# A change to a kernel

A Trainium2 kernel in raw Bass. Each change is traced through the code before it is run; then its result is given, and at the end why.

## The inputs

From the reference program:

~~~python
kernel_name = 'mk_flamingo_gated_d4_seqx_r8_bd17b5'
~~~

The reference program's inputs, by name, type and shape:

~~~text
x: float32 [32, 128, 128]
ctx_1024: float32 [32, 77, 128]
mask_BxSxS2_if1: int32 [32, 128, 77]
g_xattn: float32 [4]
g_ffn: float32 [4]
L0_xattn_W: float32 [128, 256]
L0_xattn_b: float32 [128]
L0_ffn_w_gate: float32 [384, 128]
L0_ffn_w_up: float32 [384, 128]
L0_ffn_w_down: float32 [128, 384]
L1_xattn_in_proj_weight: float32 [384, 128]
L1_xattn_in_proj_bias: float32 [384]
L1_xattn_out_w: float32 [128, 128]
L1_xattn_out_b: float32 [128]
L1_ffn_Wp: float32 [128, 128]
L1_ffn_sim_matrix: float32 [8, 128]
L1_ffn_temperature: float32 []
L1_ffn_W1: float32 [8, 128, 512]
L1_ffn_b1: float32 [8, 512]
L1_ffn_W2: float32 [8, 512, 128]
L1_ffn_b2: float32 [8, 128]
L2_xattn_Wq: float32 [128, 128]
L2_xattn_Wkv: float32 [128, 256]
L2_xattn_Wproj: float32 [128, 128]
L2_xattn_q_gamma: float32 [8]
L2_xattn_k_gamma: float32 [8]
L2_ffn_W1: float32 [128, 512]
L2_ffn_b1: float32 [512]
L2_ffn_quantum_phases: float32 [512]
L2_ffn_quantum_weights_real: float32 [512]
L2_ffn_quantum_weights_imag: float32 [512]
L2_ffn_W2: float32 [512, 128]
L2_ffn_b2: float32 [128]
L3_xattn_Wq: float32 [128, 128]
L3_xattn_Wk: float32 [128, 128]
L3_xattn_Wv: float32 [128, 128]
L3_xattn_Wo: float32 [128, 128]
L3_xattn_bo: float32 [128]
L3_ffn_gate_w: float32 [16, 128]
L3_ffn_Wg: float32 [16, 512, 128]
L3_ffn_Wu: float32 [16, 512, 128]
L3_ffn_Wd: float32 [16, 128, 512]
L3_ffn_Sg: float32 [256, 128]
L3_ffn_Su: float32 [256, 128]
L3_ffn_Sd: float32 [128, 256]
~~~

## The kernel

This version passes the check below. Parts that the changes do not touch are left out, as marked.

~~~python
from contextlib import ExitStack
import concourse.bass as bass
from concourse import mybir
F32 = mybir.dt.float32
BF16 = mybir.dt.bfloat16
I32 = mybir.dt.int32
ALU = mybir.AluOpType
ACT = mybir.ActivationFunctionType
X = mybir.AxisListType.X
RMAX = bass.bass_isa.ReduceOp.max
P = 128
D = 128
NT = 32
KEYS = 77
HEADS = 16
HD = D // HEADS
GROUPS = 4
HG = HEADS // GROUPS
NTOK = NT * P
BLK = 512
NBLK = NTOK // BLK
TB = BLK // P
MAGIC = 12582912.0
# ... lines 24 to 29 left out
class Sems:
    def __init__(self, nc, ctx, stage):
        self.nc, self.stage, self.made = nc, stage, []
        ctx.callback(self.clear)
    def one(self, name):
        self.made.append(self.nc.alloc_semaphore(f"{self.stage}_{name}"))
        return self.made[-1]
    def two(self, name):
        return [self.one(f"{name}{p}") for p in range(2)]
# ... lines 39 to 41 left out
class Chain:
    def __init__(self, eng, sem):
        self.eng, self.sem, self.n = eng, sem, 0
    def __call__(self, ins):
        ins.then_inc(self.sem, 1)
        self.n += 1
        self.eng.wait_ge(self.sem, self.n)
def constants(nc, t, d):
    with ExitStack() as ctx:
# ... lines 51 to 54 left out
        block = ctx.enter_context(nc.Block())
        @block.sync
        def _(sp):
            sp.dma_start(t["x"][:], d["x"]).then_inc(loads, 16)
            sp.dma_start(t["ctxT"][:], d["ctxT"]).then_inc(loads, 16)
            sp.dma_start(t["graw"][:, 0:4], d["g_xattn"].partition_broadcast(P)).then_inc(loads, 16)
            sp.dma_start(t["graw"][:, 4:8], d["g_ffn"].partition_broadcast(P)).then_inc(loads, 16)
            sp.wait_ge(loads, 64)
        @block.gpsimd
        def _(pool):
# ... lines 65 to 71 left out
            step(pool.affine_select(out=t["headmask"][:], in_=t["headmask"][:], compare_op=ALU.is_ge, fill=0.0,
                                    base=0, pattern=[[-HD, HEADS]], channel_multiplier=1))
            step(pool.affine_select(out=t["headmask"][:], in_=t["headmask"][:], compare_op=ALU.is_ge, fill=0.0,
                                    base=HD - 1, pattern=[[HD, HEADS]], channel_multiplier=-1))
# ... lines 76 to 81 left out
            step(pool.memset(t["minus_half"][:], -0.5))
            step(pool.memset(t["plus_half"][:], 0.5))
# ... lines 84 to 89 stand in the diff
            sc.activation(t["gate"][:], t["graw"][:], ACT.Tanh).then_inc(gates, 1)
def layernorm(nc, t, stage, row_any=None):
    with ExitStack() as ctx:
        s = Sems(nc, ctx, stage)
        steps, centred, squared, var_ready, rstd_ready, scaled, turned, kept = (
            s.one("steps"), s.one("centred"), s.one("squared"), s.one("var_ready"), s.one("rstd_ready"),
            s.two("scaled"), s.two("turned"), s.two("kept"))
        ps = t["ps"]
        small = t["small"]
        mean, var, rstd = small[:, 0:NT], small[:, NT:2 * NT], small[:, 2 * NT:3 * NT]
        x3 = t["x"][:].rearrange("p (n d) -> p n d", d=D)
        xc3 = t["xc"][:].rearrange("p (n d) -> p n d", d=D)
        wide = lambda a: a.unsqueeze(2).broadcast_to([P, NT, D])
        block = ctx.enter_context(nc.Block())
# ... lines 104 to 124 left out
        def _(pool):
            pool.wait_ge(var_ready, 1)
            pool.tensor_tensor(rstd, var, t["minus_half"][:, 0:NT], ALU.pow).then_inc(rstd_ready, 1)
        @block.tensor
        def _(pe):
            with pe.Fori(0, NBLK // 2) as j:
                for p in range(2):
                    pe.wait_ge(scaled[p], j + 1)
                    pe.wait_ge(kept[p], j)
                    for i in range(TB):
                        ins = pe.transpose(ps[:, p, i * P:i * P + P], t["stage"][p][:, i * P:i * P + P], t["ident"][:])
                    ins.then_inc(turned[p], 1)
        @block.scalar
        def _(sc):
            sc.wait_ge(centred, 1)
            sc.activation(t["xnT"][:], t["xc"][:], ACT.Square).then_inc(squared, 1)
            sc.wait_ge(rstd_ready, 1)
            with sc.Fori(0, NBLK // 2) as j:
                for p in range(2):
                    sc.wait_ge(turned[p], j + 1)
                    sc.activation(t["xnT"][:, bass.ds((2 * j + p) * BLK, BLK)], ps[:, p, :], ACT.Copy).then_inc(kept[p], 1)
# ... lines 146 to 150 left out
        ps = t["ps"]
        w = t["wstat"]
        block = ctx.enter_context(nc.Block())
        @block.sync
        def _(sp):
            sp.dma_start(w[:, 0:256], d["l0_WT"]).then_inc(loads, 16)
            sp.dma_start(t["row"][:, 0:D], d["l0_b"]).then_inc(loads, 16)
# ... lines 158 to 165 left out
                    v.tensor_scalar(t["stage"][p][:, 0:P], t["small"][:, bass.ds(2 * j + p, 1)].broadcast_to([P, P]),
                                    1.0 / KEYS, None, ALU.mult).then_inc(mean_ready[p], 1)
                    v.tensor_copy(t["stage"][p][:, P:2 * P], t["xnT"][:, bass.ds((2 * j + p) * P, P)]).then_inc(feat[p], 1)
# ... lines 169 to 171 left out
                    v.scalar_tensor_tensor(xb, ps[:, p, 0:D], t["gate"][:, 0:1], xb, ALU.mult, ALU.add).then_inc(residual[p], 1)
# ... lines 173 to 186 left out
        came, read, steps = s.two("came"), s.two("read"), s.one("steps")
        block = ctx.enter_context(nc.Block())
        n = 8
        @block.sync
        def _(sp):
            for c in range(NT // n):
                if c >= 2:
                    sp.wait_ge(read[c % 2], c // 2)
                sp.dma_start(t["maski"][c % 2][:], d["mask"][:, c * n * KEYS:(c + 1) * n * KEYS]).then_inc(came[c % 2], 16)
        @block.vector
        def _(v):
            step = Chain(v, steps)
            for c in range(NT // n):
                v.wait_ge(came[c % 2], 16 * (c // 2 + 1))
                nz = t["maskf"][:, 0:n * KEYS]
                v.tensor_scalar(nz, t["maski"][c % 2][:], 0.0, None, ALU.not_equal).then_inc(read[c % 2], 1)
                v.wait_ge(read[c % 2], c // 2 + 1)
                step(v.tensor_reduce(t["row_any"][:, c * n:c * n + n], nz.rearrange("p (n k) -> p n k", k=KEYS), X, ALU.max))
# ... lines 205 to 209 left out
        loads, made, squared, means, rooted, inverted, normed = (
            s.one("loads"), s.one("made"), s.one("squared"), s.one("means"), s.one("rooted"), s.one("inverted"), s.one("normed"))
        ps, w = t["ps"], t["wstat"]
# ... lines 213 to 215 left out
        block = ctx.enter_context(nc.Block())
        @block.sync
        def _(sp):
            sp.dma_start(w[:, 0:256], d[f"{layer}_W"][:, 0:256]).then_inc(loads, 16)
            sp.dma_start(t["cols"][:, 0:2], d[f"{layer}_gamma"]).then_inc(loads, 16)
# ... lines 221 to 230 left out
        def _(sc):
            for src, dst, wt, gamma, n, blocks, before in parts:
                with sc.Fori(0, blocks) as j:
                    sc.wait_ge(made, before + j + 1)
                    sc.activation(sq[:, 0:n], ps[:, 0, 0:n], ACT.Square).then_inc(squared, 1)
                    sc.wait_ge(means, before + j + 1)
                    sc.activation(root[:, 0:n], ps[:, 1, 0:n], ACT.Sqrt, bias=t["eps"][:]).then_inc(rooted, 1)
# ... lines 238 to 247 left out
def attention(nc, t, d, layer, gate_at, bias_qk=False, bias_v=False, bias_out=False, ready_qk=False, masked=False):
    with ExitStack() as ctx:
# ... lines 250 to 261 left out
        ps = t["ps"]
        w = t["wstat"]
        VB = ps[0:KEYS, 1, 128:128 + D]
# ... lines 265 to 270 left out
        def at(n):
            return n // 2, n % 2
        def run(eng, project, score, weigh, output=None):
# ... lines 274 to 292 left out
        block = ctx.enter_context(nc.Block())
# ... lines 294 to 322 left out
                pool.tensor_copy(t["stage"][p][:, 0:KEYS], tile_cols(t["ctxT"], j, p, KEYS)).then_inc(ctx_staged[p], 1)
# ... lines 324 to 455 left out
                v.scalar_tensor_tensor(xb, OUT, t["gate"][:, gate_at:gate_at + 1], xb, ALU.mult, ALU.add).then_inc(residual[p], 1)
# ... lines 457 to 461 left out
    C = 3
# ... lines 463 to 468 left out
        loads, steps, own_max, all_max, wq_ready, w_turned, w_kept, x_ready = (
            s.one("loads"), s.one("steps"), s.one("own_max"), s.one("all_max"), s.one("wq_ready"), s.one("w_turned"),
            s.one("w_kept"), s.one("x_ready"))
# ... lines 472 to 474 left out
        down_made, down_kept, turned, residual = s.two("down_made"), s.two("down_kept"), s.two("turned"), s.two("residual")
        ps = t["ps"]
        def sb(name, shape):
            return ctx.enter_context(nc.sbuf_tensor("l0f_" + name, shape, F32))
        up, gate = sb("up", [P, C * NTOK]), sb("gate", [P, C * NTOK])
# ... lines 480 to 484 left out
        block = ctx.enter_context(nc.Block())
        @block.sync
        def _(sp):
            sp.dma_start(wraw[:], d["l0f_W"]).then_inc(loads, 16)
# ... lines 489 to 543 left out
                    v.scalar_tensor_tensor(xb, ps[:, 2 + p, :], t["gate"][:, gate_at:gate_at + 1], xb, ALU.mult, ALU.add).then_inc(residual[p], 1)
        @block.gpsimd
        def _(pool):
            for k in range(5):
                pool.wait_ge(own_max, {0: 1, 1: 3, 2: 3, 3: 4, 4: 5}[k])
                pool.partition_all_reduce(qs[:, 4 * k + 1:4 * k + 2], qs[:, 4 * k:4 * k + 1], P, RMAX).then_inc(all_max, 1)
# ... lines 550 to 600 left out
def experts(nc, t, d, stage, E, C, kind, gate_at=None, weight=None, bias1=False, bias2=False):
    nin = 2 if kind == "glu" else 1
    width = (nin + 1) * C * P + (C if bias1 else 0)
    NQ = 2 if E > 1 else 1
    with ExitStack() as ctx:
        s = Sems(nc, ctx, stage)
        came, used = [s.one(f"came{q}") for q in range(NQ)], [s.one(f"used{q}") for q in range(NQ)]
        made, acted, h_step = s.two("made"), s.two("acted"), s.two("h_step")
        h_ready, down_made, residual = s.two("h_ready"), s.two("down_made"), s.two("residual")
        ps = t["ps"]
        def sb(name, shape):
            return ctx.enter_context(nc.sbuf_tensor(f"{stage}_sb_{name}", shape, F32))
        wb = [sb(f"w{q}", [P, width]) for q in range(NQ)]
        b2 = [sb(f"b2{q}", [1, D]) for q in range(NQ)]
        spare = sb("spare", [1, 1])
        h = [sb(f"h{p}", [P, C, BLK]) for p in range(2)]
        ga = [sb(f"ga{p}", [P, BLK]) for p in range(2)]
        sn = [sb(f"sn{p}", [P, BLK]) for p in range(2)] if kind == "sine" else None
        block = ctx.enter_context(nc.Block())
        n_in = 16 * (1 + bias2)
        def chunk_free(eng, p, m, c):
            if c >= 2:
                eng.wait_ge(h_ready[p], m * C + c - 1)
            elif p == 1:
                eng.wait_ge(h_ready[0], m * C + C - 1 + c)
            else:
                eng.wait_ge(h_ready[1], m * C)
# ... lines 628 to 642 left out
        def loops(eng, each, end=None):
# ... lines 644 to 655 left out
        HB = C // 2
# ... lines 657 to 709 left out
        def _(v):
            def end(q):
                v.memset(spare[:], 0.0).then_inc(used[q], 1)
            def each(k, q, e, j):
# ... lines 714 to 729 left out
                for p in range(2):
# ... lines 731 to 735 left out
                        v.scalar_tensor_tensor(xb, ps[:, 4 + p, :], t["gate"][:, gate_at:gate_at + 1], xb, ALU.mult, ALU.add).then_inc(residual[p], 1)
                    else:
                        for i in range(TB):
                            at = (2 * j + p) * TB + i
                            xb = t["x"][:, bass.ds(at * P, P)]
                            ins = v.scalar_tensor_tensor(xb, ps[:, 4 + p, i * P:(i + 1) * P], weight[:, bass.ds(e * NT + at, 1)], xb, ALU.mult, ALU.add)
                        ins.then_inc(residual[p], 1)
            loops(v, each, end)
def route_scores(nc, t, d, stage, E, norm):
    with ExitStack() as ctx:
        s = Sems(nc, ctx, stage + "r")
# ... lines 747 to 753 stand in the diff
        raw = ctx.enter_context(nc.sbuf_tensor(stage + "_route_raw", [P, NT, M], F32))
        sqs = [ctx.enter_context(nc.sbuf_tensor(f"{stage}_route_sq{p}", [P, BLK], F32)) for p in range(2)]
        vec = ctx.enter_context(nc.sbuf_tensor(stage + "_route_vec", [E, P], F32))
# ... lines 757 to 760 left out
        block = ctx.enter_context(nc.Block())
        @block.sync
        def _(sp):
            if norm:
                sp.dma_start(w[:, 0:128], d[f"{stage}_proj"]).then_inc(loads, 16)
                sp.dma_start(vec[:], d[f"{stage}_vec"]).then_inc(loads, 16)
                sp.dma_start(temp[:, 0:1], d[f"{stage}_temp"].partition_broadcast(P)).then_inc(loads, 16)
            else:
                sp.dma_start(G, d[f"{stage}_G"]).then_inc(loads, 16)
# ... lines 770 to 794 left out
        def _(sc):
            with sc.Fori(0, NBLK // 2) as j:
                for p in range(2):
# ... lines 798 to 802 left out
                    sc.wait_ge(made[p], j)
                    sc.activation(t["stage"][p][:], src, ACT.Copy).then_inc(kept[p], 1)
                    if norm:
# ... lines 806 to 811 stand in the diff
                pool.wait_ge(sums_ready, 1)
                pool.tensor_tensor(norms, norms, t["plus_half"][:], ALU.pow).then_inc(norms_ready, 1)
# ... lines 814 to 839 left out
                v.tensor_tensor(t["scores"][:, :, 0:E], raw[:, :, 0:E], norms.unsqueeze(2).broadcast_to([P, NT, E]), ALU.mult)
            else:
                v.tensor_copy(t["scores"][:, :, 0:E], raw[:, :, 0:E])
def top_two(nc, t, E, gate_at):
    with ExitStack() as ctx:
        s = Sems(nc, ctx, "top2")
# ... lines 846 to 852 stand in the diff
        block = ctx.enter_context(nc.Block())
        @block.gpsimd
        def _(pool):
            pool.iota(rank[:], pattern=[[0, NT], [-1, E]], base=E, channel_multiplier=0, allow_small_or_imprecise_dtypes=True).then_inc(rank_ready, 1)
        @block.vector
        def _(v):
# ... lines 859 to 869 left out
            v.tensor_tensor(p2[:], v2[:], v1[:], ALU.subtract).then_inc(shifted, 1)
            v.wait_ge(exp_ready, 1)
            step(v.tensor_scalar(p1[:], p2[:], 1.0, None, ALU.add))
# ... lines 873 to 881 stand in the diff
            sc.activation(p2[:], p2[:], ACT.Exp).then_inc(exp_ready, 1)
def top_tokens(nc, t, E, K, gate_at):
    BITS = 30
    with ExitStack() as ctx:
# ... lines 886 to 897 stand in the diff
        count, enough = sb("count", [P, E]), sb("enough", [P, E])
        ps = t["ps"]
        raw = t["scores"][:, :, 0:E]
        by_tile = lambda a: a[:].rearrange("p e n -> p n e")
        over_e = lambda a: a[:].unsqueeze(2).broadcast_to([P, NT, E])
        over_n = lambda a: a.unsqueeze(2).broadcast_to([P, E, NT])
        block = ctx.enter_context(nc.Block())
# ... lines 905 to 915 stand in the diff
        def _(sc):
            sc.wait_ge(shifted, 1)
            sc.activation(score[:], score[:], ACT.Exp).then_inc(exp_ready, 1)
        @block.tensor
        def _(pe):
            with pe.Fori(0, BITS) as j:
                pe.wait_ge(counted, j + 1)
                pe.matmul(ps[:, 0, 0:E], t["ones"][:], count[:], start=True, stop=True).then_inc(summed, 1)
            pe.wait_ge(counted, BITS + 1)
            pe.matmul(ps[:, 0, 0:E], t["ones"][:], count[:], start=True, stop=True).then_inc(summed, 1)
            flat = work[:].rearrange("p e n -> p (e n)")
            pe.wait_ge(counted, BITS + 2)
            pe.matmul(ps[:, 1, :], tri[:], flat, start=True, stop=True).then_inc(summed, 1)
            pe.matmul(ps[:, 2, :], t["ones"][:], flat, start=True, stop=True).then_inc(summed, 1)
        @block.vector
        def _(v):
            step = Chain(v, steps)
            step(v.tensor_reduce(top[:], raw, X, ALU.max))
            v.tensor_tensor(by_tile(score), raw, over_e(top), ALU.subtract).then_inc(shifted, 1)
            v.wait_ge(exp_ready, 1)
# ... lines 936 to 942 stand in the diff
                    v.wait_ge(loop_steps, j * LOOP + n)
                did(v.tensor_copy(biti[:], bit[:]), 1)
                did(v.tensor_tensor(cand[:], thr[:], biti[:].broadcast_to([P, E]), ALU.bitwise_or), 2)
                did(v.tensor_tensor(work[:], score[:], over_n(cand[:].bitcast(F32)), ALU.is_ge), 3)
                v.tensor_reduce(count[:], work[:], X, ALU.add).then_inc(counted, 1)
# ... lines 948 to 956 left out
            v.tensor_tensor(work[:], score[:], limit, ALU.is_equal).then_inc(counted, 1)
# ... lines 958 to 960 left out
            flat = lambda a: a[:].rearrange("p e n -> p (e n)")
            step(v.tensor_tensor_scan(flat(before), flat(reset), ps[:, 2, :], 0.0, ALU.mult, ALU.add))
            step(v.tensor_tensor(flat(before), flat(before), ps[:, 2, :], ALU.subtract))
            step(v.tensor_tensor(flat(before), flat(before), ps[:, 1, :], ALU.add))
# ... lines 965 to 972 stand in the diff
        loads, steps, angles, sines = s.one("loads"), s.one("steps"), s.one("angles"), s.one("sines")
        def sb(name, n):
            return ctx.enter_context(nc.sbuf_tensor("phase_" + name, [P, n], F32))
        inp, turns, whole, sc2, tmp = sb("inp", 4 * C), sb("turns", 2 * C), sb("whole", 2 * C), sb("sc2", 2 * C), sb("tmp", C)
        theta, wr, wi, b1 = (inp[:, k * C:(k + 1) * C] for k in range(4))
        block = ctx.enter_context(nc.Block())
        @block.sync
        def _(sp):
            sp.dma_start(inp[:], d["l2f_phase"]).then_inc(loads, 16)
# ... lines 982 to 1003 left out
        def _(sc):
            sc.wait_ge(angles, 1)
            sc.activation(sc2[:], turns[:], ACT.Sin, scale=TWO_PI).then_inc(sines, 1)
def build(nc, d, out, stages=range(8)):
    with ExitStack() as ctx:
        t = {}
        def sb(name, shape, dt=F32):
            t[name] = ctx.enter_context(nc.sbuf_tensor(f"sb_{name}", shape, dt))
        def sb2(name, shape, dt=F32):
            t[name] = [ctx.enter_context(nc.sbuf_tensor(f"sb_{name}{p}", shape, dt)) for p in range(2)]
        sb("x", [P, NT * D])
        sb("xc", [P, NT * D])
# ... lines 1016 to 1018 left out
        sb("gate", [P, 8])
        sb("ident", [P, P])
# ... lines 1021 to 1026 stand in the diff
        sb("onespad", [KEYS, HG, 32])
        sb("small", [P, 256])
# ... lines 1029 to 1033 left out
        sb("cols", [P, 16])
# ... lines 1035 to 1040 left out
        t["ps"] = ctx.enter_context(nc.psum_tensor("ps", [P, 8, 512], F32))
        def attention_stage(*a, **k):
            with ExitStack() as own:
                u = dict(t)
                for name, shape in (("qk", [P, P + KEYS]), ("kblk", [P, HEADS * KEYS]), ("prob", [P, HEADS, KEYS]),
                                    ("pt", [KEYS, HG, GROUPS, P]), ("oT", [P, P]), ("rden", [P, HEADS]), ("rowmax", [P, HEADS]),
# ... lines 1047 to 1060 stand in the diff
            concat_linear(nc, t, d)
        if 1 in stages:
            layernorm(nc, t, "ln1")
            quantised_ffn(nc, t, d, 4)
        if 2 in stages:
            layernorm(nc, t, "ln2")
# ... lines 1067 to 1073 stand in the diff
                t["kT"] = own.enter_context(nc.sbuf_tensor("sb_kT", [P, NT * KEYS], F32))
                rms_qk(nc, t, d, "l2x")
# ... lines 1076 to 1080 left out
        if 6 in stages:
            mask_rows(nc, t, d)
            layernorm(nc, t, "ln6", row_any=t["row_any"][:])
# ... lines 1084 to 1090 stand in the diff
            block = c2.enter_context(nc.Block())
            @block.sync
            def _(sp):
                sp.dma_start(out, t["x"][:]).then_inc(stored, 16)
                sp.wait_ge(stored, 16)
def laid_out(i):
# ... lines 1097 to 1113 left out
    def rows(w):
        E, F, _ = w.shape
        return w.reshape(E, F // P, P, D).transpose(0, 2, 1, 3).reshape(E, P, F // P * D)
    def column(b):
        E, F = b.shape
        return b.reshape(E, F // P, P).transpose(0, 2, 1)
# ... lines 1120 to 1127 stand in the diff
    f["l3f_G"] = a["L3_ffn_gate_w"].T
    turn = lambda w: w.transpose(0, 2, 1)
# ... lines 1130 to 1142 left out
~~~

## The check

Each version is built for the chip and then run in the instruction-level simulator with its race detector on. The run must end, and the outputs must be finite and agree with the reference within bounds. A version can fail by a data race, a semaphore race, a deadlock, NaN or inf, wrong values, a read of memory that it has not written, or a refusal by the build. The simulator fills memory that was never written with NaN and refuses most reads of bytes that still belong to an earlier tile. The race detector takes semaphore waits and drains, with what follows from them, as order. Queue order serves between TensorE's matmuls and transposes, except in the row-tile case below; on another engine it does not order a compute instruction's write after an earlier compute instruction's read, whatever the distance. It also counts as data races, when nothing orders them, two engines on one PSUM bank and 32-partition quadrant, reads included; two matmuls from different row tiles of one tiling mode into one bank and quadrant; and two Pool instructions in which different Q7 cores both read or both write the same 16 partitions, the cores being counted from each operand's start partition. A wait on an engine's compute instruction covers its earlier compute instructions. Most reads of SBUF or PSUM bytes last written under another tensor's name are refused, padding included.

## Change 1, to the kernel above

~~~diff
--- before.py
+++ after.py
@@ -84,6 +84,8 @@
             step(pool.memset(t["eps"][:], 1e-6))
             for b in range(2):
                 step(pool.memset(t["Vpad"][b][:], 0.0))
+            step(pool.memset(t["tri"][:], 1.0))
+            step(pool.affine_select(out=t["tri"][:], in_=t["tri"][:], compare_op=ALU.is_ge, fill=0.0, base=-1, pattern=[[1, P]], channel_multiplier=-1))
         @block.scalar
         def _(sc):
             sc.wait_ge(loads, 64)
@@ -747,7 +749,7 @@
         loads, steps, sq_ready, norm_ready, vec_ready, vec_turned, vec_kept = (
             s.one("loads"), s.one("steps"), s.one("sq_ready"), s.one("norm_ready"), s.one("vec_ready"), s.one("vec_turned"), s.one("vec_kept"))
         projected, kept, squared, made, out = s.two("projected"), s.two("kept"), s.two("squared"), s.two("made"), s.two("out")
-        sums_ready, norms_ready = s.one("sums_ready"), s.one("norms_ready")
+        sums_ready, norms_ready, reset_step = s.one("sums_ready"), s.one("norms_ready"), s.one("reset_step")
         ps, w = t["ps"], t["wstat"]
         M = E + norm
         G = w[:, 128:128 + E]
@@ -806,6 +808,9 @@
                         sc.activation(sqs[p][:], src, ACT.Square).then_inc(squared[p], 1)
         @block.gpsimd
         def _(pool):
+            pool.memset(t["reset"][:], 1.0).then_inc(reset_step, 1)
+            pool.wait_ge(reset_step, 1)
+            pool.memset(t["reset"][:, :, 0:1], 0.0)
             if norm:
                 pool.wait_ge(sq_ready, 1)
                 pool.tensor_tensor(vn[:], vn[:], t["plus_half"][0:E, 0:1], ALU.pow).then_inc(norm_ready, 1)
@@ -846,7 +851,8 @@
         steps, rank_ready, shifted, exp_ready = s.one("steps"), s.one("rank_ready"), s.one("shifted"), s.one("exp_ready")
         def sb(name, shape):
             return ctx.enter_context(nc.sbuf_tensor("top2_" + name, shape, F32))
-        rank, one, two, work, best = (sb(n, [P, NT, E]) for n in ("rank", "one", "two", "work", "best"))
+        rank, work, best = (sb(n, [P, NT, E]) for n in ("rank", "work", "best"))
+        one, two = t["hots"]
         v1, v2, first, p1, p2 = (sb(n, [P, NT]) for n in ("v1", "v2", "first", "p1", "p2"))
         sc_ = t["scores"][:, :, 0:E]
         wide = lambda a: a[:].unsqueeze(2).broadcast_to([P, NT, E])
@@ -873,9 +879,10 @@
             step(v.reciprocal(p1[:], p1[:]))
             step(v.tensor_scalar(p1[:], p1[:], t["gate"][:, gate_at:gate_at + 1], None, ALU.mult))
             step(v.tensor_tensor(p2[:], p2[:], p1[:], ALU.mult))
-            step(v.tensor_tensor(one[:], one[:], wide(p1), ALU.mult))
-            step(v.tensor_tensor(two[:], two[:], wide(p2), ALU.mult))
-            step(v.tensor_tensor(t["comb"][:, 0:E, :].rearrange("p e n -> p n e"), one[:], two[:], ALU.add))
+            step(v.tensor_tensor(t["sel"][:].rearrange("p e n -> p n e"), one[:], two[:], ALU.add))
+            step(v.tensor_tensor(work[:], one[:], wide(p1), ALU.mult))
+            step(v.tensor_tensor(best[:], two[:], wide(p2), ALU.mult))
+            step(v.tensor_tensor(t["comb"][:, 0:E, :].rearrange("p e n -> p n e"), work[:], best[:], ALU.add))
         @block.scalar
         def _(sc):
             sc.wait_ge(shifted, 1)
@@ -886,12 +893,11 @@
         s = Sems(nc, ctx, "topk")
         steps, shifted, exp_ready, loop_steps, counted, summed = (
             s.one("steps"), s.one("shifted"), s.one("exp_ready"), s.one("loop_steps"), s.one("counted"), s.one("summed"))
-        tri_steps = s.one("tri_steps")
+        start_steps = s.one("start_steps")
         def sb(name, shape, dt=F32):
             return ctx.enter_context(nc.sbuf_tensor("topk_" + name, shape, dt))
-        tri = sb("tri", [P, P])
-        score, work, sel, before = (sb(n, [P, E, NT]) for n in ("score", "work", "sel", "before"))
-        reset = sb("reset", [P, E, NT])
+        tri, reset, sel = t["tri"], t["reset"], t["sel"]
+        score, work, before = (sb(n, [P, E, NT]) for n in ("score", "work", "before"))
         top, total = sb("top", [P, NT]), sb("total", [P, NT])
         thr, cand, inc = (sb(n, [P, E], I32) for n in ("thr", "cand", "inc"))
         bit, biti = sb("bit", [P, 1]), sb("biti", [P, 1], I32)
@@ -905,11 +911,7 @@
         LOOP = 7
         @block.gpsimd
         def _(pool):
-            step = Chain(pool, tri_steps)
-            step(pool.memset(tri[:], 1.0))
-            step(pool.affine_select(out=tri[:], in_=tri[:], compare_op=ALU.is_ge, fill=0.0, base=-1, pattern=[[1, P]], channel_multiplier=-1))
-            step(pool.memset(reset[:], 1.0))
-            step(pool.memset(reset[:, :, 0:1], 0.0))
+            step = Chain(pool, start_steps)
             step(pool.memset(thr[:], 0))
             step(pool.memset(bit[:], float(2 ** (BITS - 1))))
         @block.scalar
@@ -936,7 +938,7 @@
             step(v.tensor_reduce(total[:], by_tile(score), X, ALU.add))
             step(v.reciprocal(total[:], total[:]))
             step(v.tensor_tensor(by_tile(score), by_tile(score), over_e(total), ALU.mult))
-            v.wait_ge(tri_steps, 6)
+            v.wait_ge(start_steps, 2)
             with v.Fori(0, BITS) as j:
                 def did(ins, n):
                     ins.then_inc(loop_steps, 1)
@@ -965,8 +967,347 @@
             step(v.tensor_tensor(before[:], before[:], over_n(enough[:]), ALU.is_lt))
             step(v.tensor_tensor(before[:], before[:], work[:], ALU.mult))
             step(v.tensor_tensor(sel[:], sel[:], before[:], ALU.add))
-            step(v.tensor_tensor(sel[:], sel[:], score[:], ALU.mult))
-            step(v.tensor_scalar(t["comb"][:, 0:E, :], sel[:], t["gate"][:, gate_at:gate_at + 1], None, ALU.mult))
+            step(v.tensor_tensor(score[:], sel[:], score[:], ALU.mult))
+            step(v.tensor_scalar(t["comb"][:, 0:E, :], score[:], t["gate"][:, gate_at:gate_at + 1], None, ALU.mult))
+def token_rows(nc, u, stage, E):
+    with ExitStack() as ctx:
+        s = Sems(nc, ctx, stage + "rows")
+        cleared, rows_ready, stored = s.one("cleared"), s.one("rows_ready"), s.one("stored")
+        rows = ctx.enter_context(nc.sbuf_tensor(stage + "_rows_sb", [P, NT, D + E], F32))
+        zero = ctx.enter_context(nc.sbuf_tensor(stage + "_zero", [P, D + E], F32))
+        rstd = u["small"][:, 2 * NT:3 * NT]
+        block = ctx.enter_context(nc.Block())
+        @block.gpsimd
+        def _(pool):
+            pool.memset(zero[:], 0.0).then_inc(cleared, 1)
+        @block.scalar
+        def _(sc):
+            sc.activation(rows[:, :, D:D + E], u["comb"][:].rearrange("p e n -> p n e"), ACT.Copy).then_inc(rows_ready, 1)
+        @block.vector
+        def _(v):
+            v.tensor_tensor(rows[:, :, 0:D], u["xc"][:].rearrange("p (n d) -> p n d", d=D),
+                            rstd.unsqueeze(2).broadcast_to([P, NT, D]), ALU.mult).then_inc(rows_ready, 1)
+        @block.sync
+        def _(sp):
+            by_tile = lambda a: a.rearrange("(n p) f -> p n f", p=P)
+            sp.wait_ge(cleared, 1)
+            sp.dma_start(by_tile(u["sum_rows"]), zero[:, 0:D].unsqueeze(1).broadcast_to([P, NT + 1, D])).then_inc(stored, 16)
+            sp.dma_start(u["rows"][NTOK:NTOK + P, :], zero[:]).then_inc(stored, 16)
+            sp.wait_ge(rows_ready, 2)
+            sp.dma_start(by_tile(u["rows"][0:NTOK, :]), rows[:]).then_inc(stored, 16)
+            sp.wait_ge(stored, 48)
+def slot_lists(nc, u, stage, E, NG, two_choices):
+    NHI = NG * TB if two_choices else TB
+    CH = NT
+    NC = 2 if two_choices else E
+    with ExitStack() as ctx:
+        s = Sems(nc, ctx, stage + "slots")
+        steps, sums, iotas, lo_ready, hi_ready, hot_used, listed, hot_step, taken = (
+            s.one("steps"), s.one("sums"), s.one("iotas"), s.two("lo_ready"), s.two("hi_ready"), s.two("hot_used"),
+            s.two("listed"), s.two("hot_step"), s.two("taken"))
+        def sb(name, shape, dt=F32):
+            return ctx.enter_context(nc.sbuf_tensor(f"{stage}_slots_{name}", shape, dt))
+        rank = sb("rank", [P, E, NT])
+        lo, hi, tile = sb("lo", [P, NC * CH]), sb("hi", [P, NC * CH]), sb("tile", [P, CH])
+        iota_lo, iota_hi, iota_e, iota_g = sb("iota_lo", [P, P]), sb("iota_hi", [P, NHI]), sb("iota_e", [P, E]), sb("iota_g", [P, NG])
+        token, spare_row = sb("token", [P, 1]), sb("spare_row", [P, 1])
+        lo_hot = [sb(f"lo_hot{p}", [P, CH, P], BF16) for p in range(2)]
+        hi_hot = [sb(f"hi_hot{p}", [P, CH, NHI]) for p in range(2)]
+        hi_num = [sb(f"hi_num{p}", [P, CH, 2, NHI], BF16) for p in range(2)]
+        nums = sb("nums", [P, NG * TB, 2])
+        slot, none = sb("slot", [P, NG * TB]), sb("none", [P, NG * TB])
+        if two_choices:
+            groups, first, ones_e = sb("groups", [P, E]), sb("first", [P, E]), sb("ones_e", [P, E])
+            begun = sb("begun", [P, NG, E + 1])
+            picked = sb("picked", [P, NT, E])
+            eid = sb("eid", [P, NG])
+        ps = u["ps"]
+        sel = u["sel"]
+        flat = lambda a: a[:].rearrange("p e n -> p (e n)")
+        W = E * NT
+        block = ctx.enter_context(nc.Block())
+        wide = dict(channel_multiplier=0, allow_small_or_imprecise_dtypes=True)
+        @block.gpsimd
+        def _(pool):
+            step = Chain(pool, iotas)
+            step(pool.iota(iota_lo[:], pattern=[[1, P]], base=0, **wide))
+            step(pool.iota(iota_hi[:], pattern=[[1, NHI]], base=0, **wide))
+            step(pool.iota(iota_e[:], pattern=[[1, E]], base=0, **wide))
+            step(pool.iota(iota_g[:], pattern=[[1, NG]], base=0, **wide))
+            step(pool.iota(tile[:], pattern=[[1, CH]], base=0, **wide))
+            step(pool.iota(token[:], pattern=[[0, 1]], base=1, channel_multiplier=1, allow_small_or_imprecise_dtypes=True))
+            step(pool.iota(spare_row[:], pattern=[[0, 1]], base=NTOK + 1, channel_multiplier=1, allow_small_or_imprecise_dtypes=True))
+        @block.tensor
+        def _(pe):
+            pe.matmul(ps[:, 1, 0:W], u["tri"][:], flat(sel), start=True, stop=True).then_inc(sums, 1)
+            pe.matmul(ps[:, 2, 0:W], u["ones"][:], flat(sel), start=True, stop=True).then_inc(sums, 1)
+            def product(j, p, first, last):
+                pe.wait_ge(lo_ready[p], j + 1)
+                pe.wait_ge(hi_ready[p], 2 * j + 2)
+                if not two_choices:
+                    pe.wait_ge(taken[p], j)
+                bank = 4 if two_choices else 4 + p
+                for i in range(CH):
+                    ins = pe.matmul(ps[:, bank, 0:2 * NHI], lo_hot[p][:, i, :], hi_num[p][:, i, :, :].rearrange("p k h -> p (k h)"),
+                                    start=(first and i == 0), stop=(last and i == CH - 1))
+                ins.then_inc(listed[p], 1)
+            if two_choices:
+                product(0, 0, True, False)
+                product(0, 1, False, True)
+            else:
+                with pe.Fori(0, NC // 2) as j:
+                    for p in range(2):
+                        product(j, p, True, True)
+        @block.vector
+        def _(v):
+            step = Chain(v, steps)
+            v.wait_ge(sums, 2)
+            step(v.tensor_tensor_scan(flat(rank), flat(u["reset"]), ps[:, 2, 0:W], 0.0, ALU.mult, ALU.add))
+            if two_choices:
+                v.wait_ge(iotas, 7)
+                step(v.tensor_scalar(groups[:], rank[:, :, NT - 1], 1.0 / BLK, (BLK - 1.0) / BLK - 0.5 + 0.5 / BLK, ALU.mult, ALU.add))
+                step(v.tensor_scalar(groups[:], groups[:], MAGIC, MAGIC, ALU.add, ALU.subtract))
+                step(v.memset(ones_e[:], 1.0))
+                step(v.tensor_tensor_scan(first[:], ones_e[:], groups[:], 0.0, ALU.mult, ALU.add))
+                step(v.tensor_tensor(first[:], first[:], groups[:], ALU.subtract))
+                step(v.memset(begun[:], 0.0))
+                step(v.tensor_tensor(begun[:, :, 0:E], iota_g[:].unsqueeze(2).broadcast_to([P, NG, E]),
+                                     first[:].unsqueeze(1).broadcast_to([P, NG, E]), ALU.is_ge))
+                step(v.tensor_tensor(u["of_expert"][:], begun[:, :, 0:E], begun[:, :, 1:E + 1], ALU.subtract))
+                step(v.tensor_tensor(begun[:, :, 0:E], u["of_expert"][:], iota_e[:].unsqueeze(1).broadcast_to([P, NG, E]), ALU.mult))
+                step(v.tensor_reduce(eid[:], begun[:, :, 0:E], X, ALU.add))
+                step(v.tensor_scalar(eid[:], eid[:], float(P), token[:], ALU.mult, ALU.add))
+                step(v.tensor_scalar(u["w_rows"][:], eid[:], -1.0, None, ALU.add))
+            step(v.tensor_tensor(flat(rank), flat(rank), ps[:, 2, 0:W], ALU.subtract))
+            step(v.tensor_tensor(flat(rank), flat(rank), ps[:, 1, 0:W], ALU.add))
+            if two_choices:
+                step(v.scalar_tensor_tensor(rank[:], first[:].unsqueeze(2).broadcast_to([P, E, NT]), float(BLK), rank[:], ALU.mult, ALU.add))
+                for c, hot in enumerate(u["hots"]):
+                    step(v.tensor_tensor(picked[:], hot[:], rank[:].rearrange("p e n -> p n e"), ALU.mult))
+                    step(v.tensor_reduce(lo[:, c * NT:(c + 1) * NT], picked[:], X, ALU.add))
+            else:
+                v.wait_ge(iotas, 7)
+                step(v.tensor_tensor(u["of_expert"][:], iota_g[:].unsqueeze(2).broadcast_to([P, NG, E]),
+                                     iota_e[:].unsqueeze(1).broadcast_to([P, NG, E]), ALU.is_equal))
+                step(v.tensor_copy(lo[:], flat(rank)))
+            step(v.tensor_scalar(hi[:], lo[:], 1.0 / P, -0.5 + 0.5 / P, ALU.mult, ALU.add))
+            step(v.tensor_scalar(hi[:], hi[:], MAGIC, MAGIC, ALU.add, ALU.subtract))
+            step(v.scalar_tensor_tensor(lo[:], hi[:], -float(P), lo[:], ALU.mult, ALU.add))
+            if not two_choices:
+                step(v.scalar_tensor_tensor(hi[:], hi[:], 1.0, flat(sel), ALU.add, ALU.mult))
+                step(v.tensor_scalar(hi[:], hi[:], -1.0, None, ALU.add))
+            def chunk(j, p):
+                at = bass.ds((2 * j + p) * CH, CH)
+                v.wait_ge(listed[p], j)
+                v.tensor_tensor(lo_hot[p][:], iota_lo[:].unsqueeze(1).broadcast_to([P, CH, P]),
+                                lo[:, at].unsqueeze(2).broadcast_to([P, CH, P]), ALU.is_equal).then_inc(lo_ready[p], 1)
+                v.tensor_tensor(hi_hot[p][:], iota_hi[:].unsqueeze(1).broadcast_to([P, CH, NHI]),
+                                hi[:, at].unsqueeze(2).broadcast_to([P, CH, NHI]), ALU.is_equal).then_inc(hot_step[p], 1)
+                v.wait_ge(hot_step[p], j + 1)
+                v.tensor_scalar(hi_num[p][:, :, 0, :], hi_hot[p][:], token[:], None, ALU.mult).then_inc(hi_ready[p], 1)
+                v.tensor_tensor(hi_num[p][:, :, 1, :], hi_hot[p][:], tile[:].unsqueeze(2).broadcast_to([P, CH, NHI]), ALU.mult).then_inc(hi_ready[p], 1)
+            def take(j, p):
+                v.wait_ge(listed[p], j + 1)
+                at = bass.ds((2 * j + p) * NHI, NHI) if not two_choices else slice(0, NHI)
+                bank = 4 if two_choices else 4 + p
+                v.tensor_copy(nums[:, at, :].rearrange("p h k -> p k h"), ps[:, bank, 0:2 * NHI].rearrange("p (k h) -> p k h", k=2)).then_inc(taken[p], 1)
+            if two_choices:
+                chunk(0, 0)
+                chunk(0, 1)
+                take(0, 1)
+                v.wait_ge(taken[1], 1)
+            else:
+                chunk(0, 0)
+                with v.Fori(0, NC // 2 - 1) as j:
+                    chunk(j, 1)
+                    take(j, 0)
+                    chunk(j + 1, 0)
+                    take(j, 1)
+                chunk(NC // 2 - 1, 1)
+                take(NC // 2 - 1, 0)
+                take(NC // 2 - 1, 1)
+                v.wait_ge(taken[0], NC // 2)
+                v.wait_ge(taken[1], NC // 2)
+            step(v.scalar_tensor_tensor(slot[:], nums[:, :, 1], float(P), nums[:, :, 0], ALU.mult, ALU.add))
+            step(v.tensor_scalar(none[:], slot[:], 0.0, spare_row[:], ALU.is_equal, ALU.mult))
+            step(v.scalar_tensor_tensor(slot[:], slot[:], -1.0, none[:], ALU.add, ALU.add))
+            step(v.tensor_copy(u["slots"][:], slot[:]))
+def gathered_experts(nc, u, d, stage, E, NG, C, kind, bias1=False, bias2=False):
+    nin = 2 if kind == "glu" else 1
+    width = (nin + 1) * C * P + (C if bias1 else 0) + (D if bias2 else 0)
+    HB = C // 2
+    RW = D + E
+    chosen = "w_rows" in u
+    with ExitStack() as ctx:
+        s = Sems(nc, ctx, stage)
+        w_came, x_came, x_turned, x_kept, weighed, w_step = (
+            s.two("w_came"), s.two("x_came"), s.two("x_turned"), s.two("x_kept"), s.two("weighed"), s.two("w_step"))
+        gi_ready, si_ready, wi_ready, spare_step = s.two("gi_ready"), s.two("si_ready"), s.two("wi_ready"), s.one("spare_step")
+        made, acted, h_ready, down_made, y_ready, added = (
+            s.two("made"), s.two("acted"), s.two("h_ready"), s.two("down_made"), s.two("y_ready"), s.two("added"))
+        back = s.one("back")
+        ps = u["ps"]
+        def sb2(name, shape, dt=F32):
+            return [ctx.enter_context(nc.sbuf_tensor(f"{stage}_g_{name}{p}", shape, dt)) for p in range(2)]
+        wb, xg, xgT, h, ga = sb2("w", [P, width]), sb2("xg", [P, TB, RW]), sb2("xgT", [P, BLK]), sb2("h", [P, C, BLK]), sb2("ga", [P, BLK])
+        wmul, wsel, y = sb2("wmul", [P, TB, E]), sb2("wsel", [P, TB]), sb2("y", [P, TB, D])
+        gi, si, wi, spare = sb2("gi", [P, TB], I32), sb2("si", [P, TB], I32), sb2("wi", [P, 1], I32), sb2("spare", [P, 1])
+        block = ctx.enter_context(nc.Block())
+        def at(g):
+            return g // 2, g % 2
+        def run(eng, turn, up, down, start=None):
+            turn(0, 0)
+            with eng.Fori(0, (NG - 1) // 2) as j:
+                for p in range(2):
+                    up(j, p)
+                    turn(j + p, 1 - p)
+                    down(j, p)
+            for g in range((NG - 1) // 2 * 2, NG):
+                up(*at(g))
+                if g + 1 < NG:
+                    turn(*at(g + 1))
+                down(*at(g))
+        def chunk_free(eng, j, p, c):
+            if c >= 2:
+                eng.wait_ge(h_ready[p], j * C + c - 1)
+            elif p == 1:
+                eng.wait_ge(h_ready[0], j * C + C - 1 + c)
+            else:
+                eng.wait_ge(h_ready[1], j * C)
+        def group(j, p):
+            return bass.ds(2 * j + p, 1)
+        @block.gpsimd
+        def _(pool):
+            def load_rows(j, p):
+                pool.wait_ge(x_turned[p], j)
+                pool.wait_ge(weighed[p], j)
+                pool.tensor_copy(gi[p][:], u["slots"][:, bass.ds((2 * j + p) * TB, TB)]).then_inc(gi_ready[p], 1)
+                pool.wait_ge(gi_ready[p], j + 1)
+                pool.memset(spare[0][:], 0.0)
+                for i in range(TB):
+                    pool.indirect_dma_start(out=xg[p][:, i, :], out_offset=None, in_=u["rows"],
+                                            in_offset=bass.IndirectOffsetOnAxis(ap=gi[p][:, i:i + 1], axis=0)).then_inc(x_came[p], 16)
+            def load_weights(j, p):
+                if chosen:
+                    pool.wait_ge(down_made[p], j)
+                    pool.tensor_copy(wi[p][:], u["w_rows"][:, group(j, p)]).then_inc(wi_ready[p], 1)
+                    pool.wait_ge(wi_ready[p], j + 1)
+                    pool.memset(spare[0][:], 0.0)
+                    pool.indirect_dma_start(out=wb[p][:], out_offset=None, in_=d[f"{stage}_W"],
+                                            in_offset=bass.IndirectOffsetOnAxis(ap=wi[p][:, 0:1], axis=0)).then_inc(w_came[p], 16)
+            def add_rows(j, p):
+                pool.wait_ge(y_ready[p], j + 1)
+                pool.wait_ge(added[p], 16 * TB * j)
+                pool.wait_ge(added[1 - p], 16 * TB * (j + p))
+                pool.tensor_copy(si[p][:], u["slots"][:, bass.ds((2 * j + p) * TB, TB)]).then_inc(si_ready[p], 1)
+                pool.wait_ge(si_ready[p], j + 1)
+                pool.memset(spare[0][:], 0.0)
+                for i in range(TB):
+                    pool.indirect_dma_start(out=u["sum_rows"], out_offset=bass.IndirectOffsetOnAxis(ap=si[p][:, i:i + 1], axis=0),
+                                            in_=y[p][:, i, :], in_offset=None, compute_op=ALU.add).then_inc(added[p], 16)
+            for p in range(2):
+                load_rows(0, p)
+                load_weights(0, p)
+            with pool.Fori(0, NG // 2 - 1) as j:
+                for p in range(2):
+                    load_rows(j + 1, p)
+                    add_rows(j, p)
+                    load_weights(j + 1, p)
+            for g in range(NG // 2 * 2 - 2, NG):
+                if g + 2 < NG:
+                    load_rows(*at(g + 2))
+                add_rows(*at(g))
+                if g + 2 < NG:
+                    load_weights(*at(g + 2))
+        @block.sync
+        def _(sp):
+            if not chosen:
+                with sp.Fori(0, NG // 2) as j:
+                    for p in range(2):
+                        sp.wait_ge(down_made[p], j)
+                        sp.dma_start(wb[p][:], d[f"{stage}_W"][group(j, p), :, :].rearrange("e p n -> (e p) n")).then_inc(w_came[p], 16)
+            sp.wait_ge(added[0], 16 * TB * ((NG + 1) // 2))
+            sp.wait_ge(added[1], 16 * TB * (NG // 2))
+            sums = u["sum_rows"][0:NTOK, :].rearrange("(n p) f -> p n f", p=P)
+            for q in range(4):
+                tiles = slice(q * NT // 4, (q + 1) * NT // 4)
+                sp.dma_start(u["xc"][:].rearrange("p (n d) -> p n d", d=D)[:, tiles, :], sums[:, tiles, :]).then_inc(back, 16)
+        @block.tensor
+        def _(pe):
+            def turn(j, p):
+                pe.wait_ge(x_came[p], 16 * TB * (j + 1))
+                pe.wait_ge(x_kept[p], j)
+                for i in range(TB):
+                    ins = pe.transpose(ps[:, 6 + p, i * P:(i + 1) * P], xg[p][:, i, 0:D], u["ident"][:])
+                ins.then_inc(x_turned[p], 1)
+            def up(j, p):
+                pe.wait_ge(x_kept[p], j + 1)
+                pe.wait_ge(w_came[p], 16 * (j + 1))
+                for c in range(C):
+                    b = c % 2
+                    chunk_free(pe, j, p, c)
+                    for i in range(nin):
+                        ins = pe.matmul(ps[:, 2 * b + i, :], wb[p][:, (i * C + c) * P:(i * C + c + 1) * P], xgT[p][:], start=True, stop=True)
+                    ins.then_inc(made[b], 1)
+            def down(j, p):
+                pe.wait_ge(h_ready[p], (j + 1) * C)
+                pe.wait_ge(y_ready[p], j)
+                for i in range(TB):
+                    dst = ps[:, 4 + p, i * P:(i + 1) * P]
+                    for c in range(C):
+                        ins = pe.matmul(dst, h[p][:, c, i * P:(i + 1) * P], wb[p][:, (nin * C + c) * P:(nin * C + c + 1) * P],
+                                        start=(c == 0), stop=(c == C - 1 and not bias2))
+                    if bias2:
+                        ins = pe.matmul(dst, u["ones"][0:1, 0:P], wb[p][0:1, width - D:width], start=False, stop=True)
+                ins.then_inc(down_made[p], 1)
+            run(pe, turn, up, down)
+        @block.scalar
+        def _(sc):
+            def turn(j, p):
+                sc.wait_ge(x_turned[p], j + 1)
+                sc.activation(xgT[p][:], ps[:, 6 + p, :], ACT.Copy).then_inc(x_kept[p], 1)
+            def up(j, p):
+                n = (2 * j + p) * HB
+                sc.wait_ge(w_came[p], 16 * (j + 1))
+                for c in range(C):
+                    b = c % 2
+                    sc.wait_ge(made[b], n + c // 2 + 1)
+                    if kind == "glu":
+                        chunk_free(sc, j, p, c)
+                        sc.activation(ga[b][:], ps[:, 2 * b, :], ACT.Gelu).then_inc(acted[b], 1)
+                    else:
+                        at_b1 = (nin + 1) * C * P + c
+                        sc.wait_ge(down_made[p], j)
+                        sc.activation(h[p][:, c, :], ps[:, 2 * b, :], ACT.Gelu, bias=wb[p][:, at_b1:at_b1 + 1]).then_inc(h_ready[p], 1)
+            run(sc, turn, up, lambda j, p: None)
+        @block.vector
+        def _(v):
+            def turn(j, p):
+                v.wait_ge(x_came[p], 16 * TB * (j + 1))
+                v.wait_ge(w_step[p], j)
+                v.tensor_tensor(wmul[p][:], xg[p][:, :, D:D + E], u["of_expert"][:, group(j, p), :].broadcast_to([P, TB, E]), ALU.mult).then_inc(w_step[p], 1)
+                v.wait_ge(w_step[p], j + 1)
+                v.wait_ge(y_ready[p], j)
+                v.tensor_reduce(wsel[p][:], wmul[p][:], X, ALU.add).then_inc(weighed[p], 1)
+            def up(j, p):
+                n = (2 * j + p) * HB
+                if kind == "glu":
+                    for c in range(C):
+                        b = c % 2
+                        v.wait_ge(acted[b], n + c // 2 + 1)
+                        v.wait_ge(down_made[p], j)
+                        v.tensor_tensor(h[p][:, c, :], ga[b][:], ps[:, 2 * b + 1, :], ALU.mult).then_inc(h_ready[p], 1)
+            def down(j, p):
+                v.wait_ge(down_made[p], j + 1)
+                v.wait_ge(weighed[p], j + 1)
+                v.wait_ge(added[p], 16 * TB * j)
+                v.tensor_tensor(y[p][:], ps[:, 4 + p, :].rearrange("p (i d) -> p i d", d=D),
+                                wsel[p][:].unsqueeze(2).broadcast_to([P, TB, D]), ALU.mult).then_inc(y_ready[p], 1)
+            run(v, turn, up, down)
+            for q in range(4):
+                cols = slice(q * NT * D // 4, (q + 1) * NT * D // 4)
+                v.wait_ge(back, 16 * (q + 1))
+                v.tensor_tensor(u["x"][:, cols], u["x"][:, cols], u["xc"][:, cols], ALU.add)
 def sine_constants(nc, t, d, C=4):
     with ExitStack() as ctx:
         s = Sems(nc, ctx, "phase")
@@ -1021,6 +1362,7 @@
         sb("identb", [P, P], BF16)
         sb("ones", [P, P])
         sb("minus_half", [P, 256])
+        sb("tri", [P, P])
         sb("plus_half", [P, 32])
         sb("headmask", [P, HEADS])
         sb("blockones", [P, P])
@@ -1047,14 +1389,23 @@
                                     ("rowsum", [P, HEADS])):
                     u[name] = [own.enter_context(nc.sbuf_tensor(f"{a[0]}_{name}{p}", shape, F32)) for p in range(2)]
                 attention(nc, u, d, *a, **k)
-        def routed(stage, E, gate_at, select, norm, *a, **kw):
+        def routed(stage, E, NG, gate_at, select, norm, *a, two_choices=False, **kw):
             with ExitStack() as own:
                 u = dict(t)
-                u["scores"] = own.enter_context(nc.sbuf_tensor(stage + "_route_scores", [P, NT, E], F32))
-                u["comb"] = own.enter_context(nc.sbuf_tensor(stage + "_route_comb", [P, E, NT], F32))
+                def sb(name, shape, dt=F32):
+                    return own.enter_context(nc.sbuf_tensor(f"{stage}_route_{name}", shape, dt))
+                u["scores"], u["comb"], u["sel"], u["reset"] = sb("scores", [P, NT, E]), sb("comb", [P, E, NT]), sb("sel", [P, E, NT]), sb("reset", [P, E, NT])
+                u["slots"], u["of_expert"] = sb("slots", [P, NG * TB], I32), sb("of_expert", [P, NG, E])
+                if two_choices:
+                    u["hots"] = [sb("one", [P, NT, E]), sb("two", [P, NT, E])]
+                    u["w_rows"] = sb("w_rows", [P, NG], I32)
+                u["rows"] = nc.dram_tensor(stage + "_rows", (NTOK + P, D + E), F32).ap()
+                u["sum_rows"] = nc.dram_tensor(stage + "_sum_rows", (NTOK + P, D), F32).ap()
                 route_scores(nc, u, d, stage, E, norm)
                 select(u)
-                experts(nc, u, d, stage, E, *a, weight=u["comb"][:].rearrange("p e n -> p (e n)"), **kw)
+                token_rows(nc, u, stage, E)
+                slot_lists(nc, u, stage, E, NG, two_choices)
+                gathered_experts(nc, u, d, stage, E, NG, *a, **kw)
         constants(nc, t, d)
         if 0 in stages:
             layernorm(nc, t, "ln0")
@@ -1067,7 +1418,7 @@
             attention_stage("l1x", 1, bias_qk=True, bias_v=True, bias_out=True)
         if 3 in stages:
             layernorm(nc, t, "ln3")
-            routed("l1f", 8, 5, lambda u: top_two(nc, u, 8, 5), True, 4, "gelu", bias1=True, bias2=True)
+            routed("l1f", 8, (2 * NTOK + 8 * (BLK - 1)) // BLK, 5, lambda u: top_two(nc, u, 8, 5), True, 4, "gelu", two_choices=True, bias1=True, bias2=True)
         if 4 in stages:
             layernorm(nc, t, "ln4")
             with ExitStack() as own:
@@ -1084,7 +1435,7 @@
             attention_stage("l3x", 3, bias_out=True, masked=True)
         if 7 in stages:
             layernorm(nc, t, "ln7")
-            routed("l3f", 16, 7, lambda u: top_tokens(nc, u, 16, NTOK * 2 // 16, 7), False, 4, "glu")
+            routed("l3f", 16, 16, 7, lambda u: top_tokens(nc, u, 16, BLK, 7), False, 4, "glu")
             experts(nc, t, d, "l3s", 1, 2, "glu", gate_at=7)
         with ExitStack() as c2:
             stored = c2.enter_context(nc.semaphore("stored"))
@@ -1120,8 +1471,8 @@
     up, gate, down = a["L0_ffn_w_up"], a["L0_ffn_w_gate"], a["L0_ffn_w_down"]
     f["l0f_W"] = np.concatenate([rows(up[None])[0], rows(gate[None])[0], down], 1)
     f["l1f_proj"], f["l1f_vec"], f["l1f_temp"] = a["L1_ffn_Wp"].T, a["L1_ffn_sim_matrix"], a["L1_ffn_temperature"].reshape(1)
-    f["l1f_W"] = np.concatenate([a["L1_ffn_W1"], rows(a["L1_ffn_W2"]), column(a["L1_ffn_b1"])], 2)
-    f["l1f_b2"] = a["L1_ffn_b2"]
+    b2 = np.broadcast_to(a["L1_ffn_b2"][:, None], (8, P, D))
+    f["l1f_W"] = np.concatenate([a["L1_ffn_W1"], rows(a["L1_ffn_W2"]), column(a["L1_ffn_b1"]), b2], 2).reshape(8 * P, -1)
     f["l2f_W"] = np.concatenate([a["L2_ffn_W1"][None], rows(a["L2_ffn_W2"][None]), column(a["L2_ffn_b1"][None])], 2)
     f["l2f_b2"] = a["L2_ffn_b2"][None]
     f["l2f_phase"] = np.concatenate([column(a[f"L2_ffn_{n}"][None])[0] for n in ("quantum_phases", "quantum_weights_real", "quantum_weights_imag", "b1")], 1)
~~~

### Trace

1. Hunks in the diff's order.
- `constants`: two Pool steps build `t["tri"]`.
- `route_scores`: semaphore `reset_step`; Pool fills `t["reset"]`.
- `top_two`: `one, two = t["hots"]`; `sel` is written; the products move to `work` and `best`.
- `top_tokens`: `tri`, `reset` and `sel` become shared, `start_steps` counts 2, and the last product goes into `score`.
- `token_rows` (new): DRAM `rows` and `sum_rows`.
- `slot_lists` (new): banks 1, 2, 4, 5; output `slots`, `of_expert`, `w_rows`.
- `gathered_experts` (new): indirect gathers, banks 0 to 7, scatter-add into `sum_rows`, semaphore `back`.
- `build`: `routed` takes NG, which is 12280 // 512 = 23 for l1f and 16 for l3f.
- Host: `l1f_W` is reshaped to 1024 rows of 1156; `l1f_b2` is dropped.

2. `tri` keeps 1 where `-1 - p + j >= 0`, so j > p: an exclusive prefix over partitions. Both Pool steps are chained. `reset` has a wait on `reset_step` between its two memsets, and the end of the block separates it from its readers.

3. In `top_two`, `sel` is one + two, written before the scaled products go to other buffers, and every changed instruction is a chained step. In `top_tokens` only the memsets of `thr` and `bit` remain on Pool, and the wait is `start_steps, 2`. The counts agree.

4. `token_rows`: do the zero fills or the row store escape their wait? There are three DMAs of 16 each, and `sp.wait_ge(stored, 48)` waits for the full total. Row blocks 0..4095 and 4096..4223 of `rows` are both written, as are all 33 blocks of `sum_rows`. `rows_ready` needs 2, one from ScalarE and one from VectorE, which write disjoint columns.

5. `slot_lists`, numbers. The scan gives inclusive totals per expert; subtracting bank 2 and adding bank 1 gives the rank. `groups` is round((count + 511.5)/512 - 0.5), a ceiling with no tie. The sum of ceilings is at most 23, so NG suffices. Groups past the last one belong to expert 7, through the zero column `begun[:, :, E]`. A slot without a token has `nums` of 0, so `none` gives NTOK + 1 + p and `slot` becomes 4096 + p.

6. `slot_lists`, order. Is `hi_hot[p]` rewritten while its earlier readers run? Trip j waits `listed[p] >= j`; the matmuls behind it waited for `hi_ready[p] >= 2j`, which covers both readers. For l3f, take(j, p) waits `listed[p] >= j + 1`, and PE waits `taken[p] >= j` before reusing bank 4 + p. The first trip (j = 0) needs 0 and the last (j = 7) needs 7, which the takes provide. For l1f one accumulation spans both chunks in bank 4 and is read after `listed[1] = 1`. Token numbers up to 128 and tiles up to 31 are exact in bf16.

7. `gathered_experts`, loop bounds. With NG = 23, PE runs 11 trips (groups 0..21) and then group 22; Pool loads 0 and 1, then 2..21 in ten trips, then 22. With NG = 16, PE runs 7 trips plus 14 and 15. Is there a cycle? PE turn(1,0) needs the rows of group 2, which Pool issues before it waits for y of group 0; PE down(0,0) precedes that turn. Pool then issues group 2's weights before PE needs them. No cycle is seen.

8. Reuse in that block. `wmul[p]` is rewritten after an earlier reduce, and `w_step[p] >= j` alone does not cover the reduce; `x_came[p] >= 64(j+1)` does, since `load_rows` waited `weighed[p] >= j`. `xgT` is covered by `x_turned`, whose transpose follows the preceding up on PE. `y`, `si` and `gi` are covered by `added`, `added` and `x_turned`. Weights wait for `down_made`.

9. The scatter. Between groups, `added[p] >= 64j` and `added[1-p] >= 64(j+p)` put every earlier addition first. Inside a group four DMAs are issued with no wait between them: `for i in range(TB): pool.indirect_dma_start(out=u["sum_rows"], ... compute_op=ALU.add)`. Are their rows disjoint? Real tokens of one expert are distinct. Empty slots are not: partition p of columns i = 2 and i = 3 both hold 4096 + p.

10. Does l1f have such groups? 23 * 512 = 11776 slots hold 8192 choices, so 3584 are empty. The padding of a group is a tail of the slot numbers; 3584 empties over 23 groups average 155 per group, so some group has more than 128, and at least two of its columns share a partition. A wholly unused group has all four DMAs on rows 4096..4223. The Trainium skill's DMA page says that an accumulate reads its destination and writes it later, that nothing holds the bytes between, even on one ring, and that only the semaphore of the earlier DMA orders them. The addends are zero, so values survive, but the accesses to the same DRAM bytes are unordered. If the detector takes the whole tensor as destination, any group shows the conflict.

11. The return. Four loads of `xc` are issued together with `.then_inc(back, 16)`, and VectorE waits `16 * (q + 1)`. Can `back >= 16` be met by increments of q = 1? The same DMA page says that two DMAs in flight on one semaphore can fill each other's count and that completion is not FIFO per issuing engine. So the first three waits are ambiguous and the quarter of `xc` read may still be arriving. Only the wait for 64 is sound. This is a second fault, met after the scatters of the same stage.

12. Remaining places. Every operand of the new Pool instructions is in SBUF; VectorE instructions take at most one PSUM input; the bias matmul uses row 0 on both operands. The `b2` columns are the last 128 of 1156, matching `width - D`. Whether `small` still holds rstd after `route_scores` depends partly on lines left out.

13. Forecast: the scatter collision on the spare rows comes first in l1f and happens for any routing counts; the `back` waits follow in the same stage and would be reported as a semaphore race if the detector does not track the indirect rows. A data race is the most likely first failure; a pass would need the detector to accept queue order between DMAs.

Verdict before the run: it fails with a data race (chance of passing: 35 in 100).

### Result

The version failed with a data race.

~~~text
RaceCondition: Single-core race (core 0)
READ(l1f_sum_rows) without proper synchronization with prior op WRITE(l1f_sum_rows) that updates l1f_added0 to 80, but this READ only waited on l1f_added0 >= 64 since its last clear or decrement (64 increments before that are not counted). Both are SDMA packets (numbered per (queue, engine) ring, over the whole run, in the order their producers registered them): prior is packet #32 on SWDGE queue 0 (qPoolDynamic) engine 8; current is packet #33 on SWDGE queue 0 (qPoolDynamic) engine 8: same ring (engine 8), but no packet from #32 up to (not including) #33 carries DMB, and a bit on the later pa [cut]
Prior Instruction I-2630 :  PL DMACopy out=[dt.float32@l1f_sum_rows_set:[[128, 4224], [1, 128]]] in=[dt.float32@l1f_g_y0_set:[[512, 128], [1, 128]], dt.int32@l1f_g_si0_set:[[4, 128], [1, 1]], R[Pool_last_index_2628]] queue=qPoolDynamic mode=Copy oob_is_err=True cce_op=AluOpType.add single_packet=False ant_dge_precooked=False  update:S[l1f_added0]+=16
Current Instruction I-2633 :  PL DMACopy out=[dt.float32@l1f_sum_rows_set:[[128, 4224], [1, 128]]] in=[dt.float32@l1f_g_y0_set+128:[[512, 128], [1, 128]], dt.int32@l1f_g_si0_set+1:[[4, 128], [1, 1]], R[Pool_last_index_2631]] queue=qPoolDynamic mode=Copy oob_is_err=True cce_op=AluOpType.add single_packet=False ant_dge_precooked=False  update:S[l1f_added0]+=16
~~~

## Trying a fix

Steps 9 and 10 found this: in group 2, I-2630 brings `l1f_added0` to 80 while I-2633 waited only for 64; the cut message names packets #32 and #33. Each scatter must wait for its predecessor. Step 11's `back` waits are mended too, with one semaphore per quarter.

~~~diff
--- before.py
+++ after.py
@@ -1146,5 +1146,5 @@
         made, acted, h_ready, down_made, y_ready, added = (
             s.two("made"), s.two("acted"), s.two("h_ready"), s.two("down_made"), s.two("y_ready"), s.two("added"))
-        back = s.one("back")
+        back = [s.one(f"back{q}") for q in range(4)]
         ps = u["ps"]
         def sb2(name, shape, dt=F32):
@@ -1204,4 +1204,6 @@
                 pool.memset(spare[0][:], 0.0)
                 for i in range(TB):
+                    if i > 0:
+                        pool.wait_ge(added[p], 16 * TB * j + 16 * i)
                     pool.indirect_dma_start(out=u["sum_rows"], out_offset=bass.IndirectOffsetOnAxis(ap=si[p][:, i:i + 1], axis=0),
                                             in_=y[p][:, i, :], in_offset=None, compute_op=ALU.add).then_inc(added[p], 16)
@@ -1232,5 +1234,5 @@
             for q in range(4):
                 tiles = slice(q * NT // 4, (q + 1) * NT // 4)
-                sp.dma_start(u["xc"][:].rearrange("p (n d) -> p n d", d=D)[:, tiles, :], sums[:, tiles, :]).then_inc(back, 16)
+                sp.dma_start(u["xc"][:].rearrange("p (n d) -> p n d", d=D)[:, tiles, :], sums[:, tiles, :]).then_inc(back[q], 16)
         @block.tensor
         def _(pe):
@@ -1307,5 +1309,5 @@
             for q in range(4):
                 cols = slice(q * NT * D // 4, (q + 1) * NT * D // 4)
-                v.wait_ge(back, 16 * (q + 1))
+                v.wait_ge(back[q], 16)
                 v.tensor_tensor(u["x"][:, cols], u["x"][:, cols], u["xc"][:, cols], ALU.add)
 def sine_constants(nc, t, d, C=4):
~~~

Each scatter now starts only after the full count of the one before it, so no two accumulates on `sum_rows` overlap. The waits count only DMAs that Pool has already issued, so no cycle arises. Each quarter of `xc` has its own full count of 16. Three more semaphores and a few loop wait expressions are needed. The l3f path, not reached so far, remains the main risk, though its counts agree on paper. Chance of passing: 80 in 100.

The patched version passed the check.

The run confirms that the check passes with the waits between scatters and the four `back` semaphores together, and that l3f runs too; the patched version was not run on a chip. It does not prove the `back` hunks alone. The fault is cured, with more order than needed: groups whose columns share no row also lose their scatter overlap. Giving each column its own spare rows should keep it, but `rows` and `sum_rows`, now NTOK + P rows long, would have to grow to NTOK + 4 * P, with the new rows zeroed.

## Why change 1 failed

The deciding rule is the DMA page's, and the message agrees: an accumulate reads its destination and writes it later, and being on one queue does not order the two; wait for the full count on the earlier DMA's semaphore. Before the change `experts` added into `t["x"]` in SBUF on VectorE, with no DMA.

On a chip the additions are unordered too, but the addends are zero (the spare rows' weights are zero) and `sum_rows[0:NTOK, :]` is all that is read back, so by the code the outputs escape.

The trace in hindsight. The forecast was right. Steps 9 and 10 decided it.

False: step 12, "Every operand of the new Pool instructions is in SBUF"; the indirect DMAs issued from Pool read `u["rows"]` and `d[f"{stage}_W"]` and write `u["sum_rows"]`, all in DRAM.

Step 9's columns 2 and 3 were an example; the message names columns 0 and 1. Step 10's doubt about whole-tensor tracking is likely settled against it, as group 0 was not reported. Step 11's `back` fault was never reported by a run; the patched version does not have it, using `back[q]` and a wait for 16 each. Step 12's `small` rested on left-out lines.

To carry over. When a change scatters with an accumulating indirect DMA, list the destination rows of all DMAs in flight together, padding rows included, and check that no row occurs in two of them without a semaphore wait between.
